# Splitting the per-pair router logits step into two per-chunk steps, with a new semaphore, renumbered route counts and shifted side slots

A Trainium2 kernel in raw Bass, reviewed for correctness before it was run.

## The reference

~~~python
import numpy as np
import jax
import jax.numpy as jnp
def _softmax(x, axis=-1):
    return jax.nn.softmax(x, axis=axis)
def _gelu(x):
    return jax.nn.gelu(x, approximate=True)
def _silu(x):
    return jax.nn.silu(x)
def _sigmoid(x):
    return jax.nn.sigmoid(x)
def _layernorm(x, axis=-1, eps=1e-05):
    m = jnp.mean(x, axis=axis, keepdims=True)
    v = jnp.var(x, axis=axis, keepdims=True)
    return (x - m) / jnp.sqrt(v + eps)
def _scatter_add(tgt, idx, src, axis=0):
    return tgt.at[idx].add(src)
def _segment_sum(src, seg, n):
    return jax.ops.segment_sum(src, seg, n)
kernel_name = 'mk_sandwich_d1_jaxref_r8_531cce'
def setup_inputs(seed: int=0):
    np.random.seed(seed)
    _w = jnp.asarray
    def _L0_attn_setup():
        import jax, jax.numpy as jnp
        import numpy as np
        import math
        B, S, E = (2, 256, 128)
        H, DC, DR = (16, 32, 128)
        HD = E // H
        def _linear_params(key, din, dout):
            k1, k2 = jax.random.split(key)
            bound = 1.0 / math.sqrt(din)
            w = jax.random.uniform(k1, (din, dout), minval=-bound, maxval=bound, dtype=jnp.float32)
            b = jax.random.uniform(k2, (dout,), minval=-bound, maxval=bound, dtype=jnp.float32)
            return (w, b)
        def _gelu(x):
            return jax.nn.gelu(x, approximate=False)
        def _rope_cos_sin(seq_len, d_rope):
            inv_freq = 1.0 / 10000.0 ** (jnp.arange(0, d_rope, 2, dtype=jnp.float32) / d_rope)
            t = jnp.arange(seq_len, dtype=jnp.float32)
            freqs = t[:, None] * inv_freq[None, :]
            emb = jnp.concatenate([freqs, freqs], axis=-1)
            return (jnp.cos(emb), jnp.sin(emb))
        def _apply_rope(x, cos, sin):
            d = x.shape[-1]
            x1, x2 = (x[..., :d // 2], x[..., d // 2:])
            rot = jnp.concatenate([-x2, x1], axis=-1)
            return x * cos + rot * sin
        key = jax.random.key(seed)
        ks = jax.random.split(key, 10)
        x = jax.random.normal(ks[0], (B, S, E), dtype=jnp.float32)
        wq, bq = _linear_params(ks[1], E, DC)
        wqc, bqc = _linear_params(ks[2], DC, E - DR)
        wqr, bqr = _linear_params(ks[3], E, DR)
        wkv, bkv = _linear_params(ks[4], E, DC)
        wkr, bkr = _linear_params(ks[5], E, DR)
        wkc, bkc = _linear_params(ks[6], DC, E - DR)
        wv, bv = _linear_params(ks[7], DC, E)
        wo, bo = _linear_params(ks[8], E, E)
        return dict(x=x, wq=wq, bq=bq, wqc=wqc, bqc=bqc, wqr=wqr, bqr=bqr, wkv=wkv, bkv=bkv, wkr=wkr, bkr=bkr, wkc=wkc, bkc=bkc, wv=wv, bv=bv, wo=wo, bo=bo)
    _L0_attn_in = _L0_attn_setup()
    def _L0_ffn_setup():
        import jax, jax.numpy as jnp
        import numpy as np
        EPS = 1e-05
        LN_EPS = 1e-05
        NUM_EXPERTS = 8
        TOP_K = 2
        HIDDEN = 128
        INTER = 256
        def _swiglu(x, wg, wu, wd):
            return jax.nn.silu(x @ wg) * (x @ wu) @ wd
        key = jax.random.key(seed)
        ks = jax.random.split(key, 10)
        B, S, H, I, E = (8, 512, HIDDEN, INTER, NUM_EXPERTS)
        std_h = 1.0 / np.sqrt(H)
        std_i = 1.0 / np.sqrt(I)
        return {'x': jax.random.normal(ks[0], (B, S, H), dtype=jnp.float32), 'ln_scale': jnp.ones((H,), dtype=jnp.float32), 'ln_bias': jnp.zeros((H,), dtype=jnp.float32), 'gate_w': jax.random.normal(ks[1], (E, H), dtype=jnp.float32) * 0.01, 'Wg': jax.random.normal(ks[2], (E, H, I), dtype=jnp.float32) * std_h, 'Wu': jax.random.normal(ks[3], (E, H, I), dtype=jnp.float32) * std_h, 'Wd': jax.random.normal(ks[4], (E, I, H), dtype=jnp.float32) * std_i, 'sWg': jax.random.normal(ks[5], (H, I), dtype=jnp.float32) * std_h, 'sWu': jax.random.normal(ks[6], (H, I), dtype=jnp.float32) * std_h, 'sWd': jax.random.normal(ks[7], (I, H), dtype=jnp.float32) * std_i}
    _L0_ffn_in = _L0_ffn_setup()
    _d = {'L0_attn_x': _L0_attn_in['x'], 'L0_attn_wq': _L0_attn_in['wq'], 'L0_attn_bq': _L0_attn_in['bq'], 'L0_attn_wqc': _L0_attn_in['wqc'], 'L0_attn_bqc': _L0_attn_in['bqc'], 'L0_attn_wqr': _L0_attn_in['wqr'], 'L0_attn_bqr': _L0_attn_in['bqr'], 'L0_attn_wkv': _L0_attn_in['wkv'], 'L0_attn_bkv': _L0_attn_in['bkv'], 'L0_attn_wkr': _L0_attn_in['wkr'], 'L0_attn_bkr': _L0_attn_in['bkr'], 'L0_attn_wkc': _L0_attn_in['wkc'], 'L0_attn_bkc': _L0_attn_in['bkc'], 'L0_attn_wv': _L0_attn_in['wv'], 'L0_attn_bv': _L0_attn_in['bv'], 'L0_attn_wo': _L0_attn_in['wo'], 'L0_attn_bo': _L0_attn_in['bo'], 'L0_ffn_ln_scale': _L0_ffn_in['ln_scale'], 'L0_ffn_ln_bias': _L0_ffn_in['ln_bias'], 'L0_ffn_gate_w': _L0_ffn_in['gate_w'], 'L0_ffn_Wg': _L0_ffn_in['Wg'], 'L0_ffn_Wu': _L0_ffn_in['Wu'], 'L0_ffn_Wd': _L0_ffn_in['Wd'], 'L0_ffn_sWg': _L0_ffn_in['sWg'], 'L0_ffn_sWu': _L0_ffn_in['sWu'], 'L0_ffn_sWd': _L0_ffn_in['sWd']}
    _x0 = _d['L0_attn_x']
    _d['L0_attn_x'] = jax.random.normal(jax.random.fold_in(jax.random.key(seed), 1), (4, 1024, 128), dtype=_x0.dtype)
    del _x0
    return _d
def reference(L0_attn_x, L0_attn_wq, L0_attn_bq, L0_attn_wqc, L0_attn_bqc, L0_attn_wqr, L0_attn_bqr, L0_attn_wkv, L0_attn_bkv, L0_attn_wkr, L0_attn_bkr, L0_attn_wkc, L0_attn_bkc, L0_attn_wv, L0_attn_bv, L0_attn_wo, L0_attn_bo, L0_ffn_ln_scale, L0_ffn_ln_bias, L0_ffn_gate_w, L0_ffn_Wg, L0_ffn_Wu, L0_ffn_Wd, L0_ffn_sWg, L0_ffn_sWu, L0_ffn_sWd):
    def _L0_attn_ref(x, wq, bq, wqc, bqc, wqr, bqr, wkv, bkv, wkr, bkr, wkc, bkc, wv, bv, wo, bo):
        import jax, jax.numpy as jnp
        import numpy as np
        import math
        B, S, E = (2, 256, 128)
        H, DC, DR = (16, 32, 128)
        HD = E // H
        def _linear_params(key, din, dout):
            k1, k2 = jax.random.split(key)
            bound = 1.0 / math.sqrt(din)
            w = jax.random.uniform(k1, (din, dout), minval=-bound, maxval=bound, dtype=jnp.float32)
            b = jax.random.uniform(k2, (dout,), minval=-bound, maxval=bound, dtype=jnp.float32)
            return (w, b)
        def _gelu(x):
            return jax.nn.gelu(x, approximate=False)
        def _rope_cos_sin(seq_len, d_rope):
            inv_freq = 1.0 / 10000.0 ** (jnp.arange(0, d_rope, 2, dtype=jnp.float32) / d_rope)
            t = jnp.arange(seq_len, dtype=jnp.float32)
            freqs = t[:, None] * inv_freq[None, :]
            emb = jnp.concatenate([freqs, freqs], axis=-1)
            return (jnp.cos(emb), jnp.sin(emb))
        def _apply_rope(x, cos, sin):
            d = x.shape[-1]
            x1, x2 = (x[..., :d // 2], x[..., d // 2:])
            rot = jnp.concatenate([-x2, x1], axis=-1)
            return x * cos + rot * sin
        b, s, _ = x.shape
        cq = _gelu(x @ wq + bq)
        q_c = cq @ wqc + bqc
        q_r = x @ wqr + bqr
        ckv = _gelu(x @ wkv + bkv)
        k_r = x @ wkr + bkr
        k_c = ckv @ wkc + bkc
        v = (ckv @ wv + bv).reshape(b, s, H, HD).transpose(0, 2, 1, 3)
        cos, sin = _rope_cos_sin(s, DR)
        q_r = _apply_rope(q_r, cos, sin)
        k_r = _apply_rope(k_r, cos, sin)
        q = _gelu(jnp.concatenate([q_c, q_r], axis=-1)).reshape(b, s, H, HD).transpose(0, 2, 1, 3)
        k = _gelu(jnp.concatenate([k_c, k_r], axis=-1)).reshape(b, s, H, HD).transpose(0, 2, 1, 3)
        scale = 1.0 / math.sqrt(HD)
        scores = jnp.einsum('bhqd,bhkd->bhqk', q, k) * scale
        causal = jnp.triu(jnp.ones((s, s), dtype=bool), k=1)
        scores = jnp.where(causal[None, None], -jnp.inf, scores)
        attn = jax.nn.softmax(scores, axis=-1)
        out = jnp.einsum('bhqk,bhkd->bhqd', attn, v)
        out = out.transpose(0, 2, 1, 3).reshape(b, s, E)
        return out @ wo + bo
    def _L0_ffn_ref(x, ln_scale, ln_bias, gate_w, Wg, Wu, Wd, sWg, sWu, sWd):
        import jax, jax.numpy as jnp
        import numpy as np
        EPS = 1e-05
        LN_EPS = 1e-05
        NUM_EXPERTS = 8
        TOP_K = 2
        HIDDEN = 128
        INTER = 256
        def _swiglu(x, wg, wu, wd):
            return jax.nn.silu(x @ wg) * (x @ wu) @ wd
        B, S, H = x.shape
        xf = x.reshape(-1, H)
        mu = jnp.mean(xf, axis=-1, keepdims=True)
        var = jnp.var(xf, axis=-1, keepdims=True)
        xn = (xf - mu) * jax.lax.rsqrt(var + LN_EPS) * ln_scale + ln_bias
        logits = xn @ gate_w.T
        probs = jax.nn.softmax(logits, axis=-1)
        tk_probs, tk_idx = jax.lax.top_k(probs, TOP_K)
        tk_probs = tk_probs / (jnp.sum(tk_probs, axis=-1, keepdims=True) + EPS)
        onehot = tk_idx[..., None] == jnp.arange(NUM_EXPERTS)[None, None, :]
        w = jnp.sum(tk_probs[..., None] * onehot.astype(tk_probs.dtype), axis=1)
        out = _swiglu(xf, sWg, sWu, sWd)
        for e in range(NUM_EXPERTS):
            out = out + w[:, e:e + 1] * _swiglu(xf, Wg[e], Wu[e], Wd[e])
        return out.reshape(B, S, H)
    x = L0_attn_x
    x = x + _layernorm(_L0_attn_ref(_layernorm(x, axis=-1), L0_attn_wq, L0_attn_bq, L0_attn_wqc, L0_attn_bqc, L0_attn_wqr, L0_attn_bqr, L0_attn_wkv, L0_attn_bkv, L0_attn_wkr, L0_attn_bkr, L0_attn_wkc, L0_attn_bkc, L0_attn_wv, L0_attn_bv, L0_attn_wo, L0_attn_bo), axis=-1)
    x = x + _layernorm(_L0_ffn_ref(_layernorm(x, axis=-1), L0_ffn_ln_scale, L0_ffn_ln_bias, L0_ffn_gate_w, L0_ffn_Wg, L0_ffn_Wu, L0_ffn_Wd, L0_ffn_sWg, L0_ffn_sWu, L0_ffn_sWd), axis=-1)
    return x
_drawn_inputs = setup_inputs
def setup_inputs(seed=0):
    import zlib
    import numpy as np
    out = dict(_drawn_inputs(seed))
    spreads = {'L0_ffn_ln_scale': (1.0, 0.2), 'L0_ffn_ln_bias': (0.0, 0.1)}
    factors = {'L0_attn_bqr': 14.865, 'L0_attn_bkr': 19.197}
    for name, (base, spread) in spreads.items():
        noise = np.random.default_rng([zlib.crc32(name.encode()), seed]).standard_normal(out[name].shape)
        drawn = base * np.exp(spread * noise) if base else spread * noise
        out[name] = jnp.asarray(drawn.astype(out[name].dtype))
    for name, factor in factors.items():
        out[name] = (out[name] * factor).astype(out[name].dtype)
    return out
~~~

## The kernel before

This version passed the check below.

Parts that the change does not touch are left out, as marked.

~~~python
from contextlib import ExitStack
import numpy as np
import concourse.bass as bass
from concourse import mybir
F32 = mybir.dt.float32
F32R = mybir.dt.float32r
BF16 = mybir.dt.bfloat16
I32 = mybir.dt.int32
ALU = mybir.AluOpType
ACT = mybir.ActivationFunctionType
AX_X = mybir.AxisListType.X
P = 128
B, S, E = 4, 1024, 128
H, HD = 16, 8
DC = 32
NE, INTER = 8, 256
EPS = 1e-5
SCALE = HD ** -0.5
NEG = -3.0e38
CT = 512
NT = CT // P
CHUNKS = B * S // CT
PAIRS = CHUNKS // 2
GH = 4
NG = H // GH
G = B * NG
QT = S // P
VW = HD + 1
ROWS = 9 * HD
MROWS = ROWS + 3
KROWS = 96
PAIR_OF_ONES = float(np.array([0x3F803F80], np.uint32).view(np.float32)[0])
DMA = 16
TOKENS = B * S
PICKS = 2 * TOKENS
REGION = TOKENS + P
TILES = PICKS // P + NE
SPARE = NE * REGION
SLOTS = SPARE + NE * P
XW = P + 2
COL_W, COL_ID = P, P + 1
PAIR_T = 2 * NT
T_RANK, T_BASE, T_EDGE, T_UPTO, T_TILE, T_DUMP = 0, 64, 128, 160, 224, 296
TAB_N = 368
# ... lines 45 to 63 left out
STEPS = [
# ... lines 65 to 75 left out
NS = len(STEPS)
HALF0 = 3
PTN = 4
LAG = 2
DIAGS = [[col for kt, q0, n, col in segs if q0 == kt * P] for _, segs in STEPS]
DIAG_UNTIL = [sum(len(d) for d in DIAGS[:s + 1]) for s in range(NS)]
NDIAG = DIAG_UNTIL[-1]
HEAD_ITEMS = [[(7, 0)], [(3, 0), (0, CT)], [(6, 0)], [(2, 0), (1, CT)], [(5, 0)], [(4, 0)]]
MAX_ITEMS = [(hh, tiles) for hh in range(GH) for tiles in HEAD_ITEMS]
NM = len(MAX_ITEMS)
EARLY = 8
IN_ONE = 18
# ... lines 88 to 93 left out
    early = [("max", 2, i) for i in range(EARLY)] if g + 2 < G else []
    prev = [("out", -1, 1)] if g > 0 else []
    if g == 0:
        seq = nxt[:17] + neg[:1] + nxt[17:22] + [("out", 0, 0)] + nxt[22:] + early[:4] + neg[1:] + early[4:]
    else:
        seq = nxt[:11] + prev + neg[:1] + nxt[11:] + early[:1] + [("out", 0, 0)] + early[1:4] + neg[1:] + early[4:]
    slots, at = [[] for _ in range(GH * NS)], 0
    for i, item in enumerate(seq):
        at = max(at, i * (GH * NS - 1) // max(N_ITEMS, len(seq)))
        if item[0] == "out":
            at = max(at, GH * (LAG + 2 + (0 if item[2] else HALF0 - 1)))
        slots[at].append(item)
    return slots
N_FIRST = NM + 2
N_ITEMS = NM + 2 + 2
SIDE = {"base": (0, 24), "turn": (0, 32), "project": (1, 0), "xf": (2, 36), "logits": (3, 4), "ranks": (3, 26)}
BANK_PAIRS = 2
def side_pair(g):
    return g // NG - 1
def side_items(g, slot):
    q = side_pair(g)
    return [(kind, q) for kind, at in SIDE.items()
            if q >= 0 and at == (g % NG, slot) and (kind != "base" or q == 0)]
def wide_order():
    order, n = [], 0
    for g in range(-1, G):
        for slot, items in enumerate(wide_items(g)):
            for kind, off, which in items:
                order.append((g, slot, kind, g + off, which, n))
                n += 1
            for kind, q in side_items(g, slot):
# ... lines 125 to 127 left out
WIDE = wide_order()
def used_after(kind, g, which):
    return next(n + 1 for _, _, k, gg, w, n in WIDE if (k, gg, w) == (kind, g, which))
def block_kernel(nc, x_d, wq_d, wqs_d, bq_d, wk_d, wks_d, bk_d, wkv_d, bkv_d, wv_d, bv_d, wo_d, bo_d,
                 const_d, lns_d, lnb_d, gate_d, wg_d, wu_d, wd_d, swg_d, swu_d, swd_d, cos_d, sin_d, tab_d, out_d):
    qd = nc.dram_tensor("q_parts", (B, H, 3, HD, S), BF16, kind="Internal").ap()
    kd = nc.dram_tensor("k_parts", (B, H, 3, HD, S), BF16, kind="Internal").ap()
    vd = nc.dram_tensor("v_ones", (B, P, QT, H * VW), F32, kind="Internal").ap()
    ad = nc.dram_tensor("attn", (B, NG, 2, P, NT, GH * HD), F32, kind="Internal").ap()
    xs_d = nc.dram_tensor("sorted_rows", (SLOTS, XW), F32, kind="Internal").ap()
    xm_d = nc.dram_tensor("x_mid", (CHUNKS, P, NT, E), F32, kind="Internal").ap()
    xf_d = nc.dram_tensor("xf_turned", (CHUNKS, P, CT), F32, kind="Internal").ap()
    y_d = nc.dram_tensor("expert_rows", (PICKS + TILES * P, P), F32, kind="Internal").ap()
    x_v = x_d.rearrange("b (h t p) e -> b h p t e", h=2, p=P)
    out_v = out_d.rearrange("b (h t p) e -> b h p t e", h=2, p=P)
    with ExitStack() as top:
        ps = top.enter_context(nc.psum_tensor("ps", [P, 8, CT], F32))
        psw = ps[:, :, :].rearrange("p b n -> p (b n)")
        def sb(stack, name, shape, dt=F32):
            return stack.enter_context(nc.sbuf_tensor(name, shape, dt))
        def sem(stack, name):
            return stack.enter_context(nc.semaphore(name))
# ... lines 150 to 160 left out
        RING = 3
# ... lines 162 to 172 left out
        IN_DMAS = 10
# ... lines 174 to 179 left out
        LATE = 10
# ... lines 181 to 203 left out
        def maxima(dve, n, odd, g, which):
# ... lines 205 to 212 left out
            last.then_inc(wide_used, 1)
        def ln_stats(dve, steps, base, src, st, mv, ve):
            for t in range(NT):
                last = nc.vector.bn_stats(st[:, t, :], src[:, t, :])
# ... lines 217 to 223 left out
        with ExitStack() as one:
# ... lines 225 to 266 left out
            NSTORE = 7
            W_DMAS = 10
            B_XT, B_C, B_V = 0, 5, 6
# ... lines 270 to 394 left out
            def _(dve):
# ... lines 396 to 412 left out
                def pair(j):
                    for p in range(2):
# ... lines 415 to 417 left out
                        for i in range(4):
# ... lines 419 to 424 left out
                            if i % 2:
                                dve.wait_ge(rope, 4 * c + i + 1)
                                nc.vector.tensor_tensor(direct[:, p, i // 2], direct[:, p, i // 2],
                                                        turned[:, i // 2], ALU.add).then_inc(added, 1)
                            if exists(c + 2, CHUNKS):
                                if i == 1:
# ... lines 431 to 440 left out
            def _(pe):
                def turn(c, p):
                    pe.wait_ge(xn_ok, c + 1)
                    wait(pe, xT_ok, c)
# ... lines 445 to 506 left out
        AT_DMAS = NG + 1
# ... lines 508 to 517 left out
        normed = [sem(top, f"normed{k}") for k in range(2)]
        mid_ok = sem(top, "mid_ok3")
        mid_out = [sem(top, f"mid_out{p}") for p in range(2)]
        xf_out = [sem(top, f"xf_out{p}") for p in range(2)]
        copied = sem(top, "copied")
        xf_turned = sem(top, "xf_turned")
        xfT_ok = sem(top, "xfT_ok")
        logits_ok = sem(top, "logits_ok")
        base_ok = sem(top, "base_ok")
        row_var = sem(top, "row_var")
        row_root = sem(top, "row_root")
        rt = sem(top, "route")
        ex_ok = sem(top, "ex_ok")
        ranked = sem(top, "ranked")
        sent = sem(top, "sent")
        R1, R2, R3 = 4, 22, 5
        RT = R1 + R2 + R3
        v = nc.vector
        def load_chunk(sp, c):
            wait(sp, mid_ok, c - 1)
            for hg in range(NG):
                sp.dma_start(at3[:, c % 2, :, hg * GH * HD:(hg + 1) * GH * HD], ad[c // 2, hg, c % 2]).then_inc(at_in[c % 2], DMA)
            wait(sp, normed[1], c - 1)
            wait(sp, mid_out[c % 2], DMA * (c // 2))
            sp.dma_start(x_rows[:, c % 2], x_v[c // 2, c % 2]).then_inc(at_in[c % 2], DMA)
        def store_mid(sp, c):
            sp.wait_ge(mid_ok, c + 1)
            sp.dma_start(xm_d[c], x_rows[:, c % 2]).then_inc(mid_out[c % 2], DMA)
        def store_xf(sp, c):
            sp.wait_ge(xfT_ok, c + 1)
            sp.dma_start(xf_d[c], xfT[:, c % 2]).then_inc(xf_out[c % 2], DMA)
# ... lines 549 to 567 left out
        def row_scale(pool, q):
            pool.wait_ge(built, 1)
            pool.wait_ge(row_var, 3 * q + 3)
            nc.gpsimd.tensor_tensor(rr2[:, 1], rr2[:, 0], half3[:], ALU.pow).then_inc(row_root, 1)
        def scatter(pool, q, k, t):
            if k == 0 and t == 0:
                pool.wait_ge(rt, RT * (q + 1))
                pool.wait_ge(ids_ok, 2 * (q + 1))
                pool.wait_ge(copied, DMA * 2 * (q + 1))
# ... lines 577 to 589 left out
        def norm_rows(act, c, ts):
            normalize(act, 1, c, x_rows[:, c % 2], xs[:, c % 2, 0, :, 0:E], ts)
        def keep_at(act, c, bank):
            act.wait_ge(at_turned, c + 1)
            wait(act, projected, c - 1)
            act.activation(x1T[:, c % 2], ps[:, bank], ACT.Copy).then_inc(at_kept, 1)
        def keep_proj(act, c, bank):
            act.wait_ge(projected, c + 1)
            act.activation(at3[:, c % 2].rearrange("p t e -> p (t e)"), ps[:, bank], ACT.Copy).then_inc(proj_kept, 1)
        def keep_xf(act, c, bank):
            act.wait_ge(xf_turned, c + 1)
            wait(act, logits_ok, c - 1)
            wait(act, xf_out[c % 2], DMA * (c // 2))
            act.activation(xfT[:, c % 2], ps[:, bank], ACT.Copy).then_inc(xfT_ok, 1)
        def exps(act, q):
            act.wait_ge(rt, RT * q + R1)
            act.activation(ex[:], lg[:], ACT.Exp).then_inc(ex_ok, 1)
        def prepare(dve):
            dve.wait_ge(late_in, DMA * LATE)
# ... lines 609 to 613 left out
            v.tensor_tensor(bo2[32:33], bo_all[32:33], bo_hi[32:33], ALU.subtract).then_inc(set_up, 1)
            v.tensor_scalar(gate_s[:], gate[:], cols[:, 4:5], None, ALU.mult).then_inc(set_up, 1)
            v.tensor_copy(lnb_all[:], cols[:, 5:6].to_broadcast([P, P])).then_inc(set_up, 1)
            v.memset(seen[:, 0], 0.0).then_inc(set_up, 1)
        def keep_base(dve, bank):
            dve.wait_ge(base_ok, 1)
            v.tensor_copy(base_lg[:], ps[:, bank, 0:NE]).then_inc(base_ok, 1)
        def stats(dve, k, c, src):
            p = c % 2
# ... lines 623 to 637 left out
        def shift(dve, k, c):
            dve.wait_ge(rstd_ok[k], c + 1)
            v.scalar_tensor_tensor(nb[:, k, c], mv[:, k, c, :, 0], -1.0, rstd[:, k, c], ALU.mult,
                                   ALU.mult).then_inc(shifted[k], 1)
        def add_mid(dve, c):
            dve.wait_ge(normed[0], c + 1)
            dve.wait_ge(at_in[c % 2], DMA * AT_DMAS * (c // 2 + 1))
            v.tensor_tensor(x_rows[:, c % 2], x_rows[:, c % 2], at3[:, c % 2], ALU.add).then_inc(mid_ok, 1)
        def row_var_of(dve, q):
            two = slice(2 * q, 2 * q + 2)
            a = rr2[:, 0].rearrange("p (c t) -> p c t", c=2)
            dve.wait_ge(rstd_ok[1], 2 * q + 2)
            wait(dve, row_root, q)
            v.tensor_tensor(a, rstd[:, 1, two], rstd[:, 1, two], ALU.mult).then_inc(row_var, 1)
            dve.wait_ge(row_var, 3 * q + 1)
            v.tensor_tensor(a, a, mv[:, 1, two, :, 1], ALU.mult).then_inc(row_var, 1)
            dve.wait_ge(row_var, 3 * q + 2)
            v.tensor_scalar_add(rr2[:, 0], rr2[:, 0], EPS).then_inc(row_var, 1)
        def each(a):
            return a.unsqueeze(2).to_broadcast([P, PAIR_T, NE])
        rank = tab[:, T_RANK:T_RANK + PAIR_T * NE].rearrange("p (t e) -> p t e", e=NE)
        region = tab[:, T_BASE:T_BASE + PAIR_T * NE].rearrange("p (t e) -> p t e", e=NE)
        def route1(dve, q, bank):
            n = RT * q
            dve.wait_ge(logits_ok, 2 * q + 2)
            dve.wait_ge(row_root, q + 1)
            v.tensor_tensor(lg[:], ps[:, bank, 0:PAIR_T * NE].rearrange("p (t e) -> p t e", e=NE), each(rr2[:, 1]),
                            ALU.mult).then_inc(rt, 1)
            dve.wait_ge(rt, n + 1)
            v.tensor_tensor(lg[:], lg[:], base_lg[:].unsqueeze(1).to_broadcast([P, PAIR_T, NE]), ALU.add).then_inc(rt, 1)
            dve.wait_ge(rt, n + 2)
            v.reduce_max(sc[:, 0], lg[:], AX_X).then_inc(rt, 1)
            dve.wait_ge(rt, n + 3)
            v.tensor_tensor(lg[:], lg[:], each(sc[:, 0]), ALU.subtract).then_inc(rt, 1)
        def route2_a(dve, q):
            n = RT * q + R1
            dve.wait_ge(ex_ok, q + 1)
            v.reduce_sum(sc[:, 1], ex[:], AX_X).then_inc(rt, 1)
            dve.wait_ge(rt, n + 1)
            v.reciprocal(sc[:, 1], sc[:, 1]).then_inc(rt, 1)
            dve.wait_ge(rt, n + 2)
            v.tensor_tensor(pr[:], ex[:], each(sc[:, 1]), ALU.mult).then_inc(rt, 1)
            dve.wait_ge(rt, n + 3)
            v.reduce_max(sc[:, 2], pr[:], AX_X).then_inc(rt, 1)
            dve.wait_ge(rt, n + 4)
            v.tensor_tensor(tmp[:], pr[:], each(sc[:, 2]), ALU.is_equal).then_inc(rt, 1)
        def route2_b(dve, q):
            n = RT * q + R1
            dve.wait_ge(rt, n + 5)
            v.tensor_tensor(tmp[:], tmp[:], rank, ALU.mult).then_inc(rt, 1)
            dve.wait_ge(rt, n + 6)
            v.reduce_max(sc[:, 3], tmp[:], AX_X).then_inc(rt, 1)
            dve.wait_ge(rt, n + 7)
            v.tensor_tensor(oh[:, 0], tmp[:], each(sc[:, 3]), ALU.is_equal).then_inc(rt, 1)
            dve.wait_ge(rt, n + 8)
            v.scalar_tensor_tensor(pr[:], oh[:, 0], -2.0, pr[:], ALU.mult, ALU.add).then_inc(rt, 1)
            dve.wait_ge(rt, n + 9)
            v.reduce_max(sc[:, 4], pr[:], AX_X).then_inc(rt, 1)
        def route2_c(dve, q):
            n = RT * q + R1
            dve.wait_ge(rt, n + 10)
            v.tensor_tensor(tmp[:], pr[:], each(sc[:, 4]), ALU.is_equal).then_inc(rt, 1)
            dve.wait_ge(rt, n + 11)
            v.tensor_tensor(tmp[:], tmp[:], rank, ALU.mult).then_inc(rt, 1)
            dve.wait_ge(rt, n + 12)
            v.reduce_max(sc[:, 5], tmp[:], AX_X).then_inc(rt, 1)
            dve.wait_ge(rt, n + 13)
            v.tensor_tensor(oh[:, 1], tmp[:], each(sc[:, 5]), ALU.is_equal).then_inc(rt, 1)
            dve.wait_ge(rt, n + 14)
            v.tensor_tensor(oh_b[:, q % 2], oh[:, 0], oh[:, 1], ALU.add).then_inc(rt, 1)
            dve.wait_ge(rt, n + 15)
            v.reduce_sum(sc[:, 6], oh_b[:, q % 2].rearrange("p t e -> p e t"), AX_X).then_inc(rt, 1)
        def route2_d(dve, q):
            n = RT * q + R1
            dve.wait_ge(rt, n + 16)
            v.tensor_tensor(seen[:, q + 1], seen[:, q], sc[:, 6], ALU.add).then_inc(rt, 1)
            v.tensor_tensor(sc[:, 7], sc[:, 2], sc[:, 4], ALU.add).then_inc(rt, 1)
            dve.wait_ge(rt, n + 18)
            v.tensor_scalar_add(sc[:, 7], sc[:, 7], EPS).then_inc(rt, 1)
            dve.wait_ge(rt, n + 19)
            v.reciprocal(sc[:, 7], sc[:, 7]).then_inc(rt, 1)
            dve.wait_ge(rt, n + 20)
            wait(dve, sent, scattered(q))
            for k in range(2):
                v.tensor_tensor(xs[:, :, k, :, COL_W],
                                sc[:, 2 + 2 * k].rearrange("p (c t) -> p c t", c=2),
                                sc[:, 7].rearrange("p (c t) -> p c t", c=2), ALU.mult).then_inc(rt, 1)
        def route3(dve, q, bank):
            n = RT * q + R1 + R2
            dve.wait_ge(ranked, q + 1)
            v.tensor_tensor(pr[:], ps[:, bank, 0:PAIR_T * NE].rearrange("p (t e) -> p t e", e=NE), region,
                            ALU.add).then_inc(rt, 1)
            dve.wait_ge(rt, n + 1)
            v.tensor_tensor(tmp[:], oh[:, 0], pr[:], ALU.mult).then_inc(rt, 1)
            v.tensor_tensor(ex[:], oh[:, 1], pr[:], ALU.mult).then_inc(rt, 1)
            dve.wait_ge(rt, n + 2)
            v.reduce_max(pos[:, q, 0], tmp[:], AX_X).then_inc(rt, 1)
            dve.wait_ge(rt, n + 3)
            v.reduce_max(pos[:, q, 1], ex[:], AX_X).then_inc(rt, 1)
        def turn_at(pe, c, bank):
            pe.wait_ge(at_in[c % 2], DMA * AT_DMAS * (c // 2 + 1))
            for t in range(NT):
                last = nc.tensor.transpose(ps[:, bank, t * P:(t + 1) * P], at3[:, c % 2, t], identf[:])
            last.then_inc(at_turned, 1)
        def project(pe, c, bank):
            if c == 0:
                pe.wait_ge(set_up, 8)
# ... lines 745 to 750 left out
            last.then_inc(projected, 1)
        def turn_xf(pe, c, bank):
            pe.wait_ge(normed[1], c + 1)
            for t in range(NT):
                last = nc.tensor.transpose(ps[:, bank, t * P:(t + 1) * P], xs[:, c % 2, 0, t, 0:E], identf[:])
            last.then_inc(xf_turned, 1)
        def logits(pe, c, bank):
            pe.wait_ge(xfT_ok, c + 1)
            if c == 0:
                pe.wait_ge(base_ok, 2)
            for t in range(NT):
                at = (c % 2 * NT + t) * NE
                last = nc.tensor.matmul(ps[:, bank, at:at + NE], xfT[:, c % 2, t * P:(t + 1) * P], gate_s[:],
                                        start=True, stop=True)
            last.then_inc(logits_ok, 1)
        def ranks(pe, q, bank):
            if q == 0:
                pe.wait_ge(built, 3)
            pe.wait_ge(rt, RT * q + R1 + 17)
            n = PAIR_T * NE
            picked = oh_b[:, q % 2].rearrange("p t e -> p (t e)")
# ... lines 772 to 778 left out
        with ExitStack() as two:
# ... lines 780 to 798 left out
            B_S, B_O = 4, 6
            NEG_DMAS = 2
# ... lines 801 to 871 left out
            def _(pool):
                def split_neg(g, f):
# ... lines 874 to 878 left out
                    m3, l3 = (a.rearrange("p (h q) -> p h q", q=QT) for a in (m, lf))
                    nc.gpsimd.tensor_scalar(n[0], m3, -1.0, None, ALU.mult).then_inc(split, 1)
                    pool.wait_ge(split, base + 1)
                    nc.gpsimd.tensor_tensor(l3, m3, n[0], ALU.add).then_inc(split, 1)
                    pool.wait_ge(split, base + 2)
                    nc.gpsimd.tensor_scalar(n[1], l3, -1.0, None, ALU.mult).then_inc(split, 1)
                    pool.wait_ge(split, base + 3)
                    nc.gpsimd.tensor_tensor(l3, l3, n[1], ALU.add).then_inc(split, 1)
                    pool.wait_ge(split, base + 4)
                    nc.gpsimd.tensor_scalar(n[2], l3, -1.0, None, ALU.mult).then_inc(split, 1)
                def side(g, s):
                    q, r = side_pair(g), g % NG
# ... lines 891 to 921 left out
            def _(act):
# ... lines 923 to 927 left out
                def side(g, slot):
                    q, r = side_pair(g), g % NG
                    if q < 0:
                        return
                    for p, _, at, kind, _, _, _ in of_group(g):
                        if at == slot and kind in ("turn", "project", "xf"):
                            for i in range(2):
                                keep = {"turn": keep_at, "project": keep_proj, "xf": keep_xf}[kind]
                                keep(act, 2 * q + i, bank_of(p) + i)
                    for i in range(2):
                        c, t = 2 * q + i, slot - 24 - 6 * i
                        if r == 1 and 0 <= t < NT:
                            normalize(act, 0, c, at3[:, c % 2], at3[:, c % 2], [t])
                        if r == 2 and 0 <= t < NT:
                            norm_rows(act, c, [t])
                    if (r, slot) == (3, 8):
                        exps(act, q)
                for g in range(G):
                    for s in range(NS):
                        width = sum(n for _, _, n, _ in STEPS[s][1])
                        wait(act, pv_done, NS * g + s - PTN + 1)
                        for hh in range(GH):
                            n = GH * NS * g + GH * s + hh
                            act.wait_ge(score_ready, n + 1)
                            act.activation(expT[:, (NS * g + s) % PTN, hh, 0:width], ps[:, B_S + hh % 2, 0:width],
                                           ACT.Exp, scale=SCALE).then_inc(exp_ok, 1)
                            side(g, GH * s + hh)
                        if s == LAG and g > 0:
                            keep_out(g - 1, 1)
                        if s == HALF0 + LAG:
                            keep_out(g, 0)
                keep_out(G - 1, 1)
            @block.vector
            def _(dve):
                v.memset(ps[:, B_O:B_O + 2, :], 0.0).then_inc(zeroed, 1)
                def item(p, kind, g, which, n):
                    odd = p % 2
                    if kind == "logits":
                        route1(dve, g, bank_of(p))
                    elif kind == "ranks":
                        route3(dve, g, bank_of(p))
                    elif kind == "base":
                        keep_base(dve, bank_of(p))
                    elif kind == "max":
                        dve.wait_ge(wide_ready, n + 1)
                        if which == 0:
                            wait(dve, split, 10 * (g - 1))
                        maxima(dve, n, odd, g, which)
                    elif kind == "neg":
                        dve.wait_ge(wide_ready, n + 1)
                        if g > 0:
                            dve.wait_ge(neg_in[(g - 1) % RING][which], NEG_DMAS * DMA * ((g - 1) // RING + 1))
                        v.tensor_copy(negT[:, which, :], psw[0:6 * QT, 2 * CT * odd:2 * CT * odd + P // 2]
                                      .bitcast(BF16)).then_inc(wide_used, 1)
                    elif kind == "out":
# ... lines 983 to 987 left out
                        v.tensor_tensor(att[:, which].rearrange("p t (h d) -> p (t h) d", d=HD), o[:, :, 0:HD],
                                        rsum[:, which].unsqueeze(2).to_broadcast([P, NT * GH, HD]),
                                        ALU.mult).then_inc(wide_used, 1)
                def side(g, slot):
                    q, at = side_pair(g), (g % NG, slot)
# ... lines 993 to 1000 left out
                    if at == (1, 22):
                        shift(dve, 0, 2 * q)
                        shift(dve, 0, 2 * q + 1)
                    if at == (2, 0):
                        add_mid(dve, 2 * q)
                    if at == (2, 2):
                        add_mid(dve, 2 * q + 1)
                    if at == (2, 4):
                        mid_stats(dve, 2 * q)
                    if at == (2, 8):
                        mid_stats(dve, 2 * q + 1)
                    if at == (2, 20):
                        shift(dve, 1, 2 * q)
                        shift(dve, 1, 2 * q + 1)
                        row_var_of(dve, q)
                    if at == (3, 11):
                        route2_a(dve, q)
                    if at == (3, 13):
                        route2_b(dve, q)
                    if at == (3, 17):
                        route2_c(dve, q)
                    if at == (3, 20):
                        route2_d(dve, q)
                for p, e in enumerate(WIDE):
                    if e[0] == -1 and e[5] >= IN_ONE:
                        item(p, *e[2:])
                for g in range(G):
                    if g == G - 1:
                        dve.wait_ge(late_in, DMA * LATE)
                        for i, es in enumerate((slice(0, 5), slice(5, NE + 1))):
                            v.tensor_copy(w_hi[:, es], w_gu[:, es]).then_inc(hi_ok, 1)
                            dve.wait_ge(hi_ok, i + 1)
                            v.tensor_tensor(w_lo[:, es], w_gu[:, es], w_hi[:, es], ALU.subtract).then_inc(lo_ok, 1)
                    items = of_group(g)
                    for slot in range(GH * NS):
                        side(g, slot)
                        for p, _, at, *rest in items:
                            if at == slot:
                                item(p, *rest)
                item(len(WIDE) - 1, *WIDE[-1][2:])
            @block.tensor
            def _(pe):
                def reuse(p):
                    _, _, kind, g, _, n = WIDE[p - 2]
                    if n is not None:
                        pe.wait_ge(wide_used, n + 1)
                    elif kind == "turn":
                        pe.wait_ge(at_kept, 2 * g + 2)
                    elif kind == "project":
                        pe.wait_ge(proj_kept, 2 * g + 2)
                    elif kind == "xf":
                        pe.wait_ge(xfT_ok, 2 * g + 2)
                    elif kind == "logits":
                        pe.wait_ge(rt, RT * g + 1)
                    elif kind == "ranks":
                        pe.wait_ge(rt, RT * g + R1 + R2 + 1)
                    elif kind == "base":
                        pe.wait_ge(base_ok, 2)
                def item(p, kind, g, which, n):
                    odd = p % 2
                    reuse(p)
                    if kind == "turn":
                        for i in range(2):
                            turn_at(pe, 2 * g + i, bank_of(p) + i)
                    elif kind == "project":
                        for i in range(2):
                            project(pe, 2 * g + i, bank_of(p) + i)
                    elif kind == "xf":
                        for i in range(2):
                            turn_xf(pe, 2 * g + i, bank_of(p) + i)
                    elif kind == "logits":
                        for i in range(2):
                            logits(pe, 2 * g + i, bank_of(p))
                    elif kind == "ranks":
                        ranks(pe, g, bank_of(p))
                    elif kind == "base":
                        pe.wait_ge(set_up, 8)
                        nc.tensor.matmul(ps[:, bank_of(p), 0:NE], lnb_all[:], gate[:], start=True,
                                         stop=True).then_inc(base_ok, 1)
                    elif kind == "max":
                        if which == 0:
                            pe.wait_ge(group_in[g % RING], DMA * IN_DMAS * (g // RING + 1))
                        scores_for_max(pe, odd, g, which)
                    elif kind == "neg":
                        pe.wait_ge(split, 10 * g + 5 * (which + 1))
                        nc.tensor.transpose(
                            psw[0:6 * QT, 2 * CT * odd:2 * CT * odd + P // 2].bitcast(BF16),
                            negs[:, g % 2, which].rearrange("p h s q -> p (h s q)"), identb[:]).then_inc(wide_ready, 1)
# ... lines 1089 to 1146 left out
        with ExitStack() as three:
            TILE_RING = 9
# ... lines 1149 to 1215 left out
            B_ROWS, B_PROJ, B_RT, B_GU, B_DOWN = (0, 1), (2, 3), 2, 4, 4
            MORE_AT = 2 * PAIR_T * NE
            B_RANK = 3
            B_XT, B_HT, B_Y = (0, 1), 7, 6
            LAST = PAIRS - 1
            NP = TILES // 2
            BATCH = 24
# ... lines 1223 to 1304 left out
            def _(act):
# ... lines 1306 to 1323 left out
                A, Z = CHUNKS - 2, CHUNKS - 1
# ... lines 1325 to 1395 left out
            def _(dve):
# ... lines 1397 to 1406 left out
                def out_shift(c):
                    dve.wait_ge(rstd2_ok, c + 1)
                    v.scalar_tensor_tensor(nb2[:, c], mv2[:, c, :, 0], -1.0, rstd2[:, c], ALU.mult, ALU.mult).then_inc(ln2, 1)
                def lo(c):
                    dve.wait_ge(hi_ok, c + 1)
                    v.tensor_tensor(x_lo[:, c % 2], xf_in[:, c] if c < CHUNKS - 2 else xfT[:, c % 2], x_hi[:, c % 2],
                                    ALU.subtract).then_inc(lo_ok, 1)
                def gated(c, i):
                    dve.wait_ge(sh_up, 2 * c + i + 1)
                    dve.wait_ge(sh_silu, 2 * c + i + 1)
                    wait(dve, sh_down, c)
                    v.tensor_tensor(hu[:, i], gs[:, i], ps[:, B_GU + 2 * i + 1], ALU.mult).then_inc(sh_hu, 1)
                def rows_stats(c):
                    dve.wait_ge(projected, c + 1)
                    stats(dve, 0, c, ps[:, B_PROJ[c % 2]].rearrange("p (t e) -> p t e", e=E))
                A, Z = CHUNKS - 2, CHUNKS - 1
# ... lines 1423 to 1428 left out
                lo(1)
                shift(dve, 0, Z)
                add_mid(dve, A)
                mid_stats(dve, A)
                gated(1, 0)
                add_mid(dve, Z)
                mid_stats(dve, Z)
                gated(1, 1)
                shift(dve, 1, A)
                lo(2)
                shift(dve, 1, Z)
                row_var_of(dve, LAST)
                gated(2, 0)
                gated(2, 1)
                lo(3)
                route1(dve, LAST, B_RT)
                gated(3, 0)
                route2_a(dve, LAST)
                route2_b(dve, LAST)
                gated(3, 1)
                route2_c(dve, LAST)
                lo(4)
                route2_d(dve, LAST)
                gated(4, 0)
                route3(dve, LAST, B_RANK)
                gated(4, 1)
                dve.wait_ge(counted, 1)
                edge = tab[0:1, T_EDGE:T_EDGE + TOKENS // P]
                number = tab[0:1, T_TILE:T_TILE + TILES]
                by_e = [1, TILES, NE]
                v.tensor_tensor(pad_at[:], ps[0:1, B_RT, MORE_AT:MORE_AT + NE], tab[0:1, T_BASE:T_BASE + NE],
                                ALU.add).then_inc(pad_ok, 1)
                v.tensor_tensor(over[:], ps[0:1, B_RT, MORE_AT:MORE_AT + NE].unsqueeze(2).to_broadcast([1, NE, TOKENS // P]),
                                edge.unsqueeze(1).to_broadcast([1, NE, TOKENS // P]), ALU.is_gt).then_inc(table, 1)
                dve.wait_ge(table, 1)
                v.reduce_sum(n_tiles[:, 0], over[:], AX_X).then_inc(table, 1)
                dve.wait_ge(table, 2)
                v.tensor_tensor(upto[:], tab[0:1, T_UPTO:T_UPTO + NE * NE].rearrange("p (a b) -> p a b", b=NE),
                                n_tiles[:, 0].unsqueeze(1).to_broadcast([1, NE, NE]), ALU.mult).then_inc(table, 1)
                dve.wait_ge(table, 3)
                v.reduce_sum(n_tiles[:, 1], upto[:], AX_X).then_inc(table, 1)
                dve.wait_ge(table, 4)
                v.tensor_tensor(le[:, 0], n_tiles[:, 1].unsqueeze(1).to_broadcast(by_e),
                                number.unsqueeze(2).to_broadcast(by_e), ALU.is_le).then_inc(table, 1)
                dve.wait_ge(table, 5)
                v.reduce_sum(tl[:, 0], le[:, 0], AX_X).then_inc(table, 1)
                v.tensor_tensor(le[:, 1], le[:, 0], n_tiles[:, 0].unsqueeze(1).to_broadcast(by_e), ALU.mult).then_inc(table, 1)
                dve.wait_ge(table, 7)
                v.tensor_scalar(w_at[:], tl[:, 0], float(NE - 1), 2.0 * INTER, ALU.min, ALU.mult).then_inc(table, 1)
                v.reduce_sum(tl[:, 1], le[:, 1], AX_X).then_inc(tiles_from, 1)
                v.scalar_tensor_tensor(tl[:, 2], tl[:, 0], float(REGION // P), number, ALU.mult, ALU.add).then_inc(tiles_from, 1)
                dve.wait_ge(tiles_from, 2)
                v.tensor_tensor(tl[:, 3], tl[:, 2], tl[:, 1], ALU.subtract).then_inc(table, 1)
                dve.wait_ge(table, 9)
                v.tensor_scalar(row_at[:], tl[:, 3], float(P), None, ALU.mult).then_inc(table, 1)
                for c in range(5, CHUNKS):
                    lo(c)
# ... lines 1486 to 1491 left out
                def destination(q):
# ... lines 1493 to 1496 left out
                    v.scalar_tensor_tensor(dump[:, r], xt[:, r, :, COL_ID], float(PICKS), tab[:, T_DUMP + 2 * q:T_DUMP + 2 * q + 2],
                                           ALU.is_ge, ALU.mult).then_inc(dump_ok, 1)
                    dve.wait_ge(dump_ok, q + 1)
                    v.tensor_tensor(to[:, r], dump[:, r], xt[:, r, :, COL_ID], ALU.add).then_inc(to_ok, 1)
                def tile_h(q):
                    b = 2 + 2 * (q % 2)
                    dve.wait_ge(silu_ok, q + 1)
                    wait(dve, h_turned, q - 1)
                    v.tensor_tensor(hu[:, q % 2].rearrange("p (i n) -> p i n", i=2),
                                    gs[:, q % 2].rearrange("p (i n) -> p i n", i=2), ps[:, b:b + 2, INTER:],
                                    ALU.mult).then_inc(h_ok, 1)
                def keep_hT(q):
                    dve.wait_ge(h_turned, q + 1)
# ... lines 1510 to 1521 left out
                def out_row(c):
                    dve.wait_ge(normed2, c + 1)
                    dve.wait_ge(mid_back, DMA * CHUNKS)
                    wait(dve, y_out[c % 2], DMA * (c // 2))
                    v.tensor_tensor(yo[:, c % 2], yn[:, c % 2], x_mid[:, c], ALU.add).then_inc(yo_ok, 1)
                for c in range(CHUNKS + 2):
                    if c < CHUNKS:
                        for k in range(2):
                            dve.wait_ge(y_got[CHUNKS * k + c], DMA)
                            wait(dve, z_ok, (2 * c + 1) * k)
                            v.tensor_tensor(shared[:, c], shared[:, c], y_in[:, c, k], ALU.add).then_inc(z_ok, 1)
                    if 1 <= c <= CHUNKS:
                        out_shift(c - 1)
# ... lines 1535 to 1540 left out
            def _(pe):
# ... lines 1542 to 1560 left out
                A, Z = CHUNKS - 2, CHUNKS - 1
# ... lines 1562 to 1653 left out
def route_tables():
    e, k = np.arange(NE), np.arange(TILES)
    parts = (np.tile(NE - e, PAIR_T), np.tile(REGION * e, PAIR_T), P * np.arange(TOKENS // P),
# ... lines 1657 to 1663 left out
def kernel(**inputs):
# ... lines 1665 to 1683 left out
    args = [nc.dram_tensor(n, v.shape, mybir.dt.from_np(v.dtype), kind="ExternalInput").ap() for n, v in arrays.items()]
    out = nc.dram_tensor("out", (B, S, E), F32, kind="ExternalOutput").ap()
# ... lines 1686 to 1689 left out
~~~

## The change

The router logits of a pair of chunks were one side item on the wide PSUM banks and were scaled in one vector instruction. The change makes each chunk its own item (`logits0`, `logits1`), so the tensor engine inserts a shorter burst of work at each point of the attention stream. A helper `scaled` copies one chunk's logits out of PSUM, multiplied by the row scale, and counts on `lg_ok`. `route1` then runs on the assembled `lg` tile with three counted steps instead of four, and the later routing slots move back to follow.

~~~diff
--- before.py
+++ after.py
@@ -105,9 +105,9 @@
         slots[at].append(item)
     return slots
 N_FIRST = NM + 2
 N_ITEMS = NM + 2 + 2
-SIDE = {"base": (0, 24), "turn": (0, 32), "project": (1, 0), "xf": (2, 36), "logits": (3, 4), "ranks": (3, 26)}
+SIDE = {"base": (0, 24), "turn": (0, 32), "project": (1, 0), "xf": (2, 36), "logits0": (3, 4), "logits1": (3, 8), "ranks": (3, 28)}
 BANK_PAIRS = 2
 def side_pair(g):
     return g // NG - 1
 def side_items(g, slot):
@@ -529,9 +529,10 @@
         rt = sem(top, "route")
         ex_ok = sem(top, "ex_ok")
         ranked = sem(top, "ranked")
         sent = sem(top, "sent")
-        R1, R2, R3 = 4, 22, 5
+        lg_ok = sem(top, "lg_ok")
+        R1, R2, R3 = 3, 22, 5
         RT = R1 + R2 + R3
         v = nc.vector
         def load_chunk(sp, c):
             wait(sp, mid_ok, c - 1)
@@ -656,19 +657,21 @@
         def each(a):
             return a.unsqueeze(2).to_broadcast([P, PAIR_T, NE])
         rank = tab[:, T_RANK:T_RANK + PAIR_T * NE].rearrange("p (t e) -> p t e", e=NE)
         region = tab[:, T_BASE:T_BASE + PAIR_T * NE].rearrange("p (t e) -> p t e", e=NE)
-        def route1(dve, q, bank):
+        def scaled(dve, c, bank):
+            i = slice(c % 2 * NT, (c % 2 + 1) * NT)
+            dve.wait_ge(logits_ok, c + 1)
+            dve.wait_ge(row_root, c // 2 + 1)
+            v.tensor_tensor(lg[:, i], ps[:, bank, c % 2 * NT * NE:(c % 2 + 1) * NT * NE].rearrange("p (t e) -> p t e", e=NE),
+                            rr2[:, 1, i].unsqueeze(2).to_broadcast([P, NT, NE]), ALU.mult).then_inc(lg_ok, 1)
+        def route1(dve, q):
             n = RT * q
-            dve.wait_ge(logits_ok, 2 * q + 2)
-            dve.wait_ge(row_root, q + 1)
-            v.tensor_tensor(lg[:], ps[:, bank, 0:PAIR_T * NE].rearrange("p (t e) -> p t e", e=NE), each(rr2[:, 1]),
-                            ALU.mult).then_inc(rt, 1)
+            dve.wait_ge(lg_ok, 2 * q + 2)
+            v.tensor_tensor(lg[:], lg[:], base_lg[:].unsqueeze(1).to_broadcast([P, PAIR_T, NE]), ALU.add).then_inc(rt, 1)
             dve.wait_ge(rt, n + 1)
-            v.tensor_tensor(lg[:], lg[:], base_lg[:].unsqueeze(1).to_broadcast([P, PAIR_T, NE]), ALU.add).then_inc(rt, 1)
+            v.reduce_max(sc[:, 0], lg[:], AX_X).then_inc(rt, 1)
             dve.wait_ge(rt, n + 2)
-            v.reduce_max(sc[:, 0], lg[:], AX_X).then_inc(rt, 1)
-            dve.wait_ge(rt, n + 3)
             v.tensor_tensor(lg[:], lg[:], each(sc[:, 0]), ALU.subtract).then_inc(rt, 1)
         def route2_a(dve, q):
             n = RT * q + R1
             dve.wait_ge(ex_ok, q + 1)
@@ -939,9 +942,9 @@
                         if r == 1 and 0 <= t < NT:
                             normalize(act, 0, c, at3[:, c % 2], at3[:, c % 2], [t])
                         if r == 2 and 0 <= t < NT:
                             norm_rows(act, c, [t])
-                    if (r, slot) == (3, 8):
+                    if (r, slot) == (3, 12):
                         exps(act, q)
                 for g in range(G):
                     for s in range(NS):
                         width = sum(n for _, _, n, _ in STEPS[s][1])
@@ -961,10 +964,13 @@
             def _(dve):
                 v.memset(ps[:, B_O:B_O + 2, :], 0.0).then_inc(zeroed, 1)
                 def item(p, kind, g, which, n):
                     odd = p % 2
-                    if kind == "logits":
-                        route1(dve, g, bank_of(p))
+                    if kind == "logits0":
+                        scaled(dve, 2 * g, bank_of(p))
+                    elif kind == "logits1":
+                        scaled(dve, 2 * g + 1, bank_of(p))
+                        route1(dve, g)
                     elif kind == "ranks":
                         route3(dve, g, bank_of(p))
                     elif kind == "base":
                         keep_base(dve, bank_of(p))
@@ -1012,15 +1018,15 @@
                     if at == (2, 20):
                         shift(dve, 1, 2 * q)
                         shift(dve, 1, 2 * q + 1)
                         row_var_of(dve, q)
-                    if at == (3, 11):
+                    if at == (3, 15):
                         route2_a(dve, q)
-                    if at == (3, 13):
+                    if at == (3, 17):
                         route2_b(dve, q)
-                    if at == (3, 17):
+                    if at == (3, 20):
                         route2_c(dve, q)
-                    if at == (3, 20):
+                    if at == (3, 22):
                         route2_d(dve, q)
                 for p, e in enumerate(WIDE):
                     if e[0] == -1 and e[5] >= IN_ONE:
                         item(p, *e[2:])
@@ -1049,10 +1055,12 @@
                     elif kind == "project":
                         pe.wait_ge(proj_kept, 2 * g + 2)
                     elif kind == "xf":
                         pe.wait_ge(xfT_ok, 2 * g + 2)
-                    elif kind == "logits":
-                        pe.wait_ge(rt, RT * g + 1)
+                    elif kind == "logits0":
+                        pe.wait_ge(lg_ok, 2 * g + 1)
+                    elif kind == "logits1":
+                        pe.wait_ge(lg_ok, 2 * g + 2)
                     elif kind == "ranks":
                         pe.wait_ge(rt, RT * g + R1 + R2 + 1)
                     elif kind == "base":
                         pe.wait_ge(base_ok, 2)
@@ -1067,11 +1075,12 @@
                             project(pe, 2 * g + i, bank_of(p) + i)
                     elif kind == "xf":
                         for i in range(2):
                             turn_xf(pe, 2 * g + i, bank_of(p) + i)
-                    elif kind == "logits":
-                        for i in range(2):
-                            logits(pe, 2 * g + i, bank_of(p))
+                    elif kind == "logits0":
+                        logits(pe, 2 * g, bank_of(p))
+                    elif kind == "logits1":
+                        logits(pe, 2 * g + 1, bank_of(p))
                     elif kind == "ranks":
                         ranks(pe, g, bank_of(p))
                     elif kind == "base":
                         pe.wait_ge(set_up, 8)
@@ -1440,9 +1449,11 @@
                 row_var_of(dve, LAST)
                 gated(2, 0)
                 gated(2, 1)
                 lo(3)
-                route1(dve, LAST, B_RT)
+                scaled(dve, A, B_RT)
+                scaled(dve, Z, B_RT)
+                route1(dve, LAST)
                 gated(3, 0)
                 route2_a(dve, LAST)
                 route2_b(dve, LAST)
                 gated(3, 1)
~~~

## The check

The check is the build for the chip, then a run in the instruction-level simulator with its race detector on. The run must end, and the outputs must be finite and agree with the reference within bounds. The ways it can end:

A. it passes
B. a data race: two accesses to the same memory (SBUF, PSUM or DRAM) that nothing orders, a PSUM bank conflict among them
C. a semaphore race: a wait that different increments can meet, or an increment or clear that is not ordered with a wait and can change what the wait sees
D. deadlock or hang: instructions wait on each other for ever, whether the build finds the cycle, the simulator stops, or the run times out
E. NaN or inf turns up in an output or on the way
F. wrong values: finite, but they differ from the reference by more than the check allows
G. a read of memory that was never written or still holds another tile's data, or an access out of bounds
H. the build refuses the kernel: no space, an operand or instruction that the hardware rules do not allow, or a check of the builder such as low-precision accumulation
I. the chip stops the program with an error

## The review, before the run

**Route counts.** `route1` now increments `rt` three times: add, reduce_max, subtract. `route2_a` to `route2_d` give 5+5+6+6 = 22 and `route3` gives 5. So RT = 30, matching `R1, R2, R3 = 3, 22, 5`. `exps` waits for 30q+3, the subtract. `ranks` waits for R1+17, the `seen` add. `scatter` waits for 30(q+1). These are symbolic and agree.

**`lg_ok`.** Only the vector engine increments it, once per chunk in order. `route1` waits for 2q+2. `reuse` waits for 2g+1 or 2g+2, where g is the pair number. All are consistent.

**`lg` reuse.** `scaled` for pair q+1 overwrites `lg`, which ACT read in `exps(q)`. The vector engine has already waited on `ex_ok` in `route2_a(q)`. Safe.

**`rr2`, `base_lg`.** `scaled` waits on `row_root` at c//2+1, the old q+1. `base_lg` is covered through `logits_ok`, since PE waits `base_ok` ≥ 2 at c == 0. Safe.

**Shapes.** `logits` writes columns (c%2·4+t)·8. `scaled` reads 0:32 or 32:64 and writes the matching half of `lg`. Safe. The arithmetic is unchanged.

**Wide banks in part two.** Each pair adds one item, so later parity shifts, but PE and DVE both derive the bank from `p`. With 40 slots, the wide items near here fall at 4, 5, 6 and 8 in pairs 0 and 1. In pairs 0 and 1 `logits0` is therefore p and `logits1` is p+4, on the same bank pair. Item p+2 waits for `lg_ok` ≥ 2q+1 before PE writes those banks again. Safe.

**Deadlock.** The chain is `route1` at slot 8, `exps` at 12, then `route2_a` to `route2_d` at 15, 17, 20, 22, and `ranks` at 28. Each wait points to an earlier slot, or to earlier work in the same slot. The second `neg` sits at slot 32, still after `route3`, even if the pool does its scatter before that split. Moving `route2_d` later only loosens its `sent` wait.

**Part three, last pair.** This place deserves the least trust. Both calls use one bank: `scaled(dve, A, B_RT)` and `scaled(dve, Z, B_RT)`, with `B_RT` = 2, A = 6 and Z = 7.

The old `route1` waited for `logits_ok` ≥ 8, so both chunks' matmuls had finished before the vector engine read bank 2. Now `scaled(A)` waits only for `logits_ok` ≥ 7 and `row_root` ≥ 4. PE may then be writing `logits(Z)` into bank 2, columns 32:64, on all 128 partitions, while DVE reads columns 0:32 of the same bank and partitions.

`logits(Z)` itself waits only on `xfT_ok` ≥ 8, so nothing holds it behind `scaled(A)`. The `reuse` protection of part two does not exist here. The bytes are disjoint, but the Trainium skill's PSUM page makes the bank and quadrant the unit of collision, disjoint columns included.

The only rescue would be PE program order. If `logits(Z)` precedes the matmul behind `sh_up` ≥ 6, the preceding `gated(2, 1)` already implies it has finished. The PE schedule is not shown. The vector order `gated(2, 0)`, `gated(2, 1)`, `lo(3)`, then routing suggests the logits lie between the shared-expert work of chunks 2 and 3. In that case A and Z run nearly back to back and the read meets the write. Several other places in the kernel keep engines on separate banks: `B_S + hh % 2`, the halves of `B_O`, and `B_RANK` apart from `B_RT`.

**Remaining doubts.** One more semaphore could exceed the supply, but that is unlikely. A hidden reference to the old kind name would break the build; none is visible.

Chances: A 39%, B 50%, C 2%, D 4%, E 0%, F 2%, G 1%, H 2%, I 0%.

Forecast: B.

## The result

The version failed with a data race.

~~~text
PsumBankConflict: PSUM bank conflict (core 0): DVE READ(ps) and the earlier PE WRITE(ps) both use PSUM bank 2, partitions 0-31, and nothing orders them: the earlier instruction is PE instruction #3296 and engine DVE is only synchronized with PE instructions through #3292. Two engines may not access one 2048-byte PSUM bank within the same 32-partition quadrant at the same time, reads included and whether or not their bytes overlap (here partitions 0-127 on PE and 0-127 on DVE): the bank is one single-ported RAM per partition and the hardware does not arbitrate. On trn2 the NEFF runs to completion and NRT reports TRAINIUM_NC_ERROR_TYPE_PSUM_COLLISION (NRT_EXEC_COMPLETED_WITH_ERR, code 1004), a colliding read can return corrupted data and a colliding Activation or DVE write is mostly dropped; measured for every pairing of a PE write, an Activation read or write and a DVE read or write in one block, clean across quadrants and across banks. Order the two with a semaphore wait, or put them on different banks. (neuron-cc's scheduler fences such pairs, in a pass concourse does not run; Tile serializes the accesses to each PSUM bank.)
Prior Instruction I-13065 :  PE Matmult out=[dt.float32@ps_set+1080:[[4096, 128], [1, 8]]] in=[dt.float32@gate_scaled_set:[[8, 128], [1, 8]], dt.float32@rows_turned_set+896:[[1024, 128], [1, 128]]] start_tensor_calc=True stop_tensor_calc=True tile_size=(128, 128) tile_position=(0, 0)  update:S[logits_ok]++1
Current Instruction I-12184 : DVE TensorTensor wait:S[row_root]>=4 out=[dt.float32@logits_set:[[64, 128], [1, 32]]] in=[dt.float32@ps_set+1024:[[4096, 128], [1, 32]], dt.float32@rstd_rows_set+8:[[16, 128], [1, 4], [0, 8]]] op=AluOpType.mult  update:S[lg_ok]++1
~~~

## The repair

A later version passed the same check. Against the failing version:

~~~diff
--- before.py
+++ after.py
@@ -1445,19 +1445,19 @@
                 gated(1, 1)
                 shift(dve, 1, A)
                 lo(2)
                 shift(dve, 1, Z)
                 row_var_of(dve, LAST)
                 gated(2, 0)
                 gated(2, 1)
                 lo(3)
                 scaled(dve, A, B_RT)
-                scaled(dve, Z, B_RT)
+                scaled(dve, Z, B_RANK)
                 route1(dve, LAST)
                 gated(3, 0)
                 route2_a(dve, LAST)
                 route2_b(dve, LAST)
                 gated(3, 1)
                 route2_c(dve, LAST)
                 lo(4)
                 route2_d(dve, LAST)
                 gated(4, 0)
@@ -1581,19 +1581,19 @@
                 gate_up(1, 0)
                 gate_up(1, 1)
                 down(1)
                 turn_xf(pe, A, B_ROWS[0])
                 gate_up(2, 0)
                 turn_xf(pe, Z, B_ROWS[1])
                 pe.wait_ge(normed[0], CHUNKS)
                 logits(pe, A, B_RT)
                 gate_up(2, 1)
-                logits(pe, Z, B_RT)
+                logits(pe, Z, B_RANK)
                 down(2)
                 gate_up(3, 0)
                 gate_up(3, 1)
                 down(3)
                 gate_up(4, 0)
                 ranks(pe, LAST, B_RANK)
                 pe.wait_ge(rt, RT * LAST + R1 + 17)
                 nc.tensor.matmul(ps[:, B_RT, MORE_AT:MORE_AT + NE], ones_b[:], seen[:, PAIRS], start=True,
                                  stop=True).then_inc(counted, 1)
~~~

## Which parts matter

Each of these was run through the same check:

- only the part of the repair at lines 1454 to 1454 (from `scaled(dve, Z, B_RT)`) of the failing version: failed with a data race, as before
- only the part of the repair at lines 1590 to 1590 (from `logits(pe, Z, B_RT)`) of the failing version: gave wrong values ("output 0 (4, 1024, 128): relative error 1.386e-01 (under 2e-2 is asked for); farthest at (3, 638, 116): 1.136993646621704 for -2.540576457977295")

## Why

The fault is in part three, in the last pair of chunks, where `A, Z = CHUNKS - 2, CHUNKS - 1` gives A = 6 and Z = 7. Both chunks' logits go to one PSUM bank, `B_RT` = 2. The vector engine now reads that bank in two steps: `scaled(dve, A, B_RT)` and then `scaled(dve, Z, B_RT)`.

The old `route1` waited with `dve.wait_ge(logits_ok, 2 * q + 2)`. For q = 3 that is 8, so both chunks' matmuls had finished before bank 2 was read. The new `scaled` waits with `dve.wait_ge(logits_ok, c + 1)`, which is 7 for A. The eighth increment, Z's, is no longer required.

The repair's context shows the tensor engine's order: `logits(pe, A, B_RT)`, `gate_up(2, 1)`, `logits(pe, Z, B_RT)`. The vector engine runs `gated(2, 1)`, then `lo(3)`, then `scaled(dve, A, B_RT)`. `gated(2, 1)` waits for `sh_up` ≥ 6, and that work comes just before `logits(Z)`. No wait on either side orders Z's writes against A's read.

The tool's numbers fit:
- The write is at `ps_set+1080`. Bank 2 starts at element 1024, and the offset 56 is (1·4 + 3)·8, so this is the last of Z's four matmuls. It carries `update:S[logits_ok]++1`.
- The read is at `ps_set+1024`, 32 columns wide, with `wait:S[row_root]>=4`. For c = 6, `c // 2 + 1` is 4, so this is `scaled(A)`.
- The writer is #3296 and the vector engine is synchronized through #3292. The gap of four fits Z's four matmuls, with #3292 the end of `gate_up(2, 1)`. Its body is left out, so that last step is inferred.

The columns are disjoint (0:32 and 32:64), but the bank and partitions are the same, and that is what the checker tests.

The repair moves Z's logits to `B_RANK` = 3, in the matmul and in the read. The line that removes the conflict is `logits(pe, Z, B_RANK)`. Run alone, it reported no race but gave wrong values. `scaled(Z)` still read columns 32:64 of bank 2, which the logits of A do not fill. By `B_PROJ` = (2, 3) they probably hold A's projection. The farthest error, at batch 3 and token 638, lies in chunk 7, which is Z.

The line `scaled(dve, Z, B_RANK)` alone left Z's matmuls in bank 2, and the race stayed. Both lines are needed, and the repair has no others.

This is a cure. While the vector engine reads A in bank 2, Z's writes go to bank 3. `scaled(Z)` reads bank 3 only after `logits_ok` ≥ 8. The later `ranks(pe, LAST, B_RANK)` waits on `rt`, which the vector engine raises after that read.

Waiting for `logits_ok` ≥ 8 before the read of A would also order the pair (not run). The split in part two is unchanged in the version that passed.

## On a chip

It can do harm on a chip: the Trainium skill's PSUM page says that a tensor-engine write and a vector-engine read of one bank and quadrant at the same time raise `PSUM_COLLISION`, even at disjoint columns, and that the colliding read mostly returns wrong data. Here that could corrupt chunk A's router logits. Nothing shown settles whether the two would really overlap in time, since `lo(3)` and the waits before it may give the four short matmuls time to finish.

## The review in hindsight

The review was right in letter and in place. The deciding step was to compare the old and new waits outside the part that has `reuse`: "Now `scaled(A)` waits only for `logits_ok` ≥ 7". It joined this with both calls using bank 2 and with the rule that disjoint columns still collide.

It also named a possible rescue, tensor-engine order relative to `sh_up` ≥ 6, and rightly marked it as not visible. The repair's context shows that `logits(Z)` comes just after `gate_up(2, 1)`, so that rescue does not exist. The guess that A and Z run "nearly back to back" was slightly off, since `gate_up(2, 1)` lies between them.

One count that the printed code does not support lies in a part that proved safe. "With 40 slots, the wide items near here fall at 4, 5, 6 and 8" rests on a step list that is left out. The count was not needed: `reuse(p)` waits on item p-2 before each wide item, so the same argument holds wherever `logits1` falls.

## What to carry to other kernels

When one wait for a whole result is split into waits for its parts, check whether the parts share a PSUM bank. The old wait may also have kept the reader away while the other part was being written, and disjoint columns do not replace it. Check every place that calls the split code, because one path may have a bank-reuse wait that another lacks. If a part moves to another bank, change writer and reader together: here either change alone failed.
